# Window-attention phase: order of work inside the per-group step on the Pool and TensorE queues, by group parity

A Trainium2 kernel in raw Bass, reviewed for correctness before it was run.

## The reference

~~~python
import numpy as np
import jax
import jax.numpy as jnp
def _softmax(x, axis=-1):
    return jax.nn.softmax(x, axis=axis)
def _gelu(x):
    return jax.nn.gelu(x, approximate=True)
def _silu(x):
    return jax.nn.silu(x)
def _sigmoid(x):
    return jax.nn.sigmoid(x)
def _layernorm(x, axis=-1, eps=1e-05):
    m = jnp.mean(x, axis=axis, keepdims=True)
    v = jnp.var(x, axis=axis, keepdims=True)
    return (x - m) / jnp.sqrt(v + eps)
def _scatter_add(tgt, idx, src, axis=0):
    return tgt.at[idx].add(src)
def _segment_sum(src, seg, n):
    return jax.ops.segment_sum(src, seg, n)
kernel_name = 'mk_conv_preact_d2_conv_nchw256_r2_c597e8'
def setup_inputs(seed: int=0):
    np.random.seed(seed)
    _w = jnp.asarray
    def _rec_inputs():
        import jax
        import jax.numpy as jnp
        _gk = jax.random.key(seed)
        x = -8.268e-05 + 0.9999 * jax.random.normal(jax.random.fold_in(_gk, 1), (4, 128, 112, 112), jnp.float32)
        return x
    x = _rec_inputs()
    def _L0_conv_setup():
        import jax, jax.numpy as jnp
        import numpy as np
        WIN = 8
        HEADS = 8
        LN_EPS = 1e-05
        key = jax.random.key(seed)
        ks = jax.random.split(key, 4)
        B, C, H, W = (4, 128, 112, 112)
        x = jax.random.normal(ks[0], (B, C, H, W), jnp.float32)
        ln_gamma = jnp.ones((C,), jnp.float32)
        ln_beta = jnp.zeros((C,), jnp.float32)
        s_in = float(np.sqrt(6.0 / (C + 3 * C)))
        w_qkv = jax.random.uniform(ks[1], (3 * C, C), jnp.float32, -s_in, s_in)
        b_qkv = jnp.zeros((3 * C,), jnp.float32)
        s_out = float(np.sqrt(6.0 / (C + C)))
        w_out = jax.random.uniform(ks[2], (C, C), jnp.float32, -s_out, s_out)
        b_out = jnp.zeros((C,), jnp.float32)
        return {'x': x, 'ln_gamma': ln_gamma, 'ln_beta': ln_beta, 'w_qkv': w_qkv, 'b_qkv': b_qkv, 'w_out': w_out, 'b_out': b_out}
    _L0_conv_all = _L0_conv_setup()
    _L0_conv_in = {k: v for k, v in _L0_conv_all.items() if k in ('ln_gamma', 'ln_beta', 'w_qkv', 'b_qkv', 'w_out', 'b_out')}
    del _L0_conv_all
    def _L1_conv_setup():
        import jax, jax.numpy as jnp
        import numpy as np
        B, C, H, W = (8, 128, 32, 32)
        NH = 8
        CM = 1024
        EPS = 1e-05
        def _repbn(x, g, b, m, v, alpha):
            bn = (x - m) * jax.lax.rsqrt(v + EPS) * g + b
            return bn + alpha * x
        key = jax.random.key(seed)
        ks = jax.random.split(key, 16)
        n = lambda k, s: jax.random.normal(k, s, dtype=jnp.float32) * 0.02
        return {'x': jax.random.normal(ks[0], (B, C, H, W), dtype=jnp.float32), 'Wqkv': n(ks[1], (C, 3 * C)), 'bqkv': n(ks[2], (3 * C,)), 'dw_w': n(ks[3], (C, 1, 3, 3)), 'dw_b': n(ks[4], (C,)), 'Wproj': n(ks[5], (C, C)), 'bproj': n(ks[6], (C,)), 'bn1_g': jnp.ones((C,), jnp.float32), 'bn1_b': jnp.zeros((C,), jnp.float32), 'bn1_m': n(ks[7], (C,)), 'bn1_v': jax.random.uniform(ks[8], (C,), dtype=jnp.float32) + 0.5, 'alpha1': jnp.ones((1,), jnp.float32), 'Wfc1': n(ks[9], (C, CM)), 'bfc1': n(ks[10], (CM,)), 'Wfc2': n(ks[11], (CM, C)), 'bfc2': n(ks[12], (C,)), 'bn2_g': jnp.ones((C,), jnp.float32), 'bn2_b': jnp.zeros((C,), jnp.float32), 'bn2_m': n(ks[13], (C,)), 'bn2_v': jax.random.uniform(ks[14], (C,), dtype=jnp.float32) + 0.5, 'alpha2': jnp.ones((1,), jnp.float32)}
    _L1_conv_all = _L1_conv_setup()
    _L1_conv_in = {k: v for k, v in _L1_conv_all.items() if k in ('Wqkv', 'bqkv', 'dw_w', 'dw_b', 'Wproj', 'bproj', 'bn1_g', 'bn1_b', 'bn1_m', 'bn1_v', 'alpha1', 'Wfc1', 'bfc1', 'Wfc2', 'bfc2', 'bn2_g', 'bn2_b', 'bn2_m', 'bn2_v', 'alpha2')}
    del _L1_conv_all
    return {'x': x, 'L0_conv_ln_gamma': _L0_conv_in['ln_gamma'], 'L0_conv_ln_beta': _L0_conv_in['ln_beta'], 'L0_conv_w_qkv': _L0_conv_in['w_qkv'], 'L0_conv_b_qkv': _L0_conv_in['b_qkv'], 'L0_conv_w_out': _L0_conv_in['w_out'], 'L0_conv_b_out': _L0_conv_in['b_out'], 'L1_conv_Wqkv': _L1_conv_in['Wqkv'], 'L1_conv_bqkv': _L1_conv_in['bqkv'], 'L1_conv_dw_w': _L1_conv_in['dw_w'], 'L1_conv_dw_b': _L1_conv_in['dw_b'], 'L1_conv_Wproj': _L1_conv_in['Wproj'], 'L1_conv_bproj': _L1_conv_in['bproj'], 'L1_conv_bn1_g': _L1_conv_in['bn1_g'], 'L1_conv_bn1_b': _L1_conv_in['bn1_b'], 'L1_conv_bn1_m': _L1_conv_in['bn1_m'], 'L1_conv_bn1_v': _L1_conv_in['bn1_v'], 'L1_conv_alpha1': _L1_conv_in['alpha1'], 'L1_conv_Wfc1': _L1_conv_in['Wfc1'], 'L1_conv_bfc1': _L1_conv_in['bfc1'], 'L1_conv_Wfc2': _L1_conv_in['Wfc2'], 'L1_conv_bfc2': _L1_conv_in['bfc2'], 'L1_conv_bn2_g': _L1_conv_in['bn2_g'], 'L1_conv_bn2_b': _L1_conv_in['bn2_b'], 'L1_conv_bn2_m': _L1_conv_in['bn2_m'], 'L1_conv_bn2_v': _L1_conv_in['bn2_v'], 'L1_conv_alpha2': _L1_conv_in['alpha2']}
def reference(x, L0_conv_ln_gamma, L0_conv_ln_beta, L0_conv_w_qkv, L0_conv_b_qkv, L0_conv_w_out, L0_conv_b_out, L1_conv_Wqkv, L1_conv_bqkv, L1_conv_dw_w, L1_conv_dw_b, L1_conv_Wproj, L1_conv_bproj, L1_conv_bn1_g, L1_conv_bn1_b, L1_conv_bn1_m, L1_conv_bn1_v, L1_conv_alpha1, L1_conv_Wfc1, L1_conv_bfc1, L1_conv_Wfc2, L1_conv_bfc2, L1_conv_bn2_g, L1_conv_bn2_b, L1_conv_bn2_m, L1_conv_bn2_v, L1_conv_alpha2):
    import jax
    import jax.numpy as jnp
    def _L0_conv_ref(x, ln_gamma, ln_beta, w_qkv, b_qkv, w_out, b_out):
        import jax, jax.numpy as jnp
        import numpy as np
        WIN = 8
        HEADS = 8
        LN_EPS = 1e-05
        B, C, H, W = x.shape
        w = WIN
        h = HEADS
        d = C // h
        T = w * w
        xb = jnp.transpose(x, (0, 2, 3, 1))
        win = xb.reshape(B, H // w, w, W // w, w, C)
        win = win.transpose(0, 1, 3, 2, 4, 5).reshape(-1, T, C)
        mu = jnp.mean(win, axis=-1, keepdims=True)
        var = jnp.var(win, axis=-1, keepdims=True)
        xn = (win - mu) * jax.lax.rsqrt(var + LN_EPS) * ln_gamma + ln_beta
        qkv = xn @ w_qkv.T + b_qkv
        q, k, v = jnp.split(qkv, 3, axis=-1)
        def to_heads(t):
            return t.reshape(t.shape[0], T, h, d).transpose(0, 2, 1, 3)
        q, k, v = (to_heads(q), to_heads(k), to_heads(v))
        scale = 1.0 / np.sqrt(d)
        scores = jnp.einsum('nhqd,nhkd->nhqk', q * scale, k)
        attn = jax.nn.softmax(scores, axis=-1)
        o = jnp.einsum('nhqk,nhkd->nhqd', attn, v)
        o = o.transpose(0, 2, 1, 3).reshape(-1, T, C)
        o = o @ w_out.T + b_out
        out = o.reshape(B, H // w, W // w, w, w, C)
        out = out.transpose(0, 1, 3, 2, 4, 5).reshape(B, H, W, C)
        return jnp.transpose(out, (0, 3, 1, 2))
    def _L1_conv_ref(x, Wqkv, bqkv, dw_w, dw_b, Wproj, bproj, bn1_g, bn1_b, bn1_m, bn1_v, alpha1, Wfc1, bfc1, Wfc2, bfc2, bn2_g, bn2_b, bn2_m, bn2_v, alpha2):
        import jax, jax.numpy as jnp
        import numpy as np
        B, C, H, W = (8, 128, 32, 32)
        NH = 8
        CM = 1024
        EPS = 1e-05
        def _repbn(x, g, b, m, v, alpha):
            bn = (x - m) * jax.lax.rsqrt(v + EPS) * g + b
            return bn + alpha * x
        b, c, h, w = x.shape
        n = h * w
        hd = c // NH
        scale = hd ** (-0.5)
        t = x.reshape(b, c, n).transpose(0, 2, 1)
        qkv = (t @ Wqkv + bqkv).reshape(b, n, 3, NH, hd).transpose(2, 0, 3, 1, 4)
        q, k, v = (qkv[0], qkv[1], qkv[2])
        q = jax.nn.relu(q) * scale
        k = jax.nn.relu(k)
        ctx = jnp.einsum('bhnd,bhne->bhde', k, v)
        out = jnp.einsum('bhnd,bhde->bhne', q, ctx)
        out = out.transpose(0, 2, 1, 3).reshape(b, n, c)
        img = out.transpose(0, 2, 1).reshape(b, c, h, w)
        img = jax.lax.conv_general_dilated(img, dw_w, (1, 1), 'SAME', feature_group_count=c)
        img = img + dw_b[None, :, None, None]
        out = img.reshape(b, c, n).transpose(0, 2, 1)
        out = out @ Wproj + bproj
        t = _repbn(t + out, bn1_g, bn1_b, bn1_m, bn1_v, alpha1)
        ff = jax.nn.gelu(t @ Wfc1 + bfc1, approximate=False) @ Wfc2 + bfc2
        t = _repbn(t + ff, bn2_g, bn2_b, bn2_m, bn2_v, alpha2)
        return t.transpose(0, 2, 1).reshape(b, c, h, w)
    def _gn(v, G=32, eps=1e-05):
        B_, C_, H_, W_ = v.shape
        g = v.reshape(B_, G, C_ // G, H_, W_)
        m = jnp.mean(g, axis=(2, 3, 4), keepdims=True)
        s = jnp.var(g, axis=(2, 3, 4), keepdims=True)
        return ((g - m) / jnp.sqrt(s + eps)).reshape(v.shape)
    def _ln_c(v, eps=1e-06):
        m = jnp.mean(v, axis=1, keepdims=True)
        s = jnp.var(v, axis=1, keepdims=True)
        return (v - m) / jnp.sqrt(s + eps)
    def _ln_t(v, eps=1e-05):
        m = jnp.mean(v, axis=-1, keepdims=True)
        s = jnp.var(v, axis=-1, keepdims=True)
        return (v - m) / jnp.sqrt(s + eps)
    def _to_tokens(v):
        B_, C_, H_, W_ = v.shape
        return v.reshape(B_, C_, H_ * W_).transpose(0, 2, 1)
    def _from_tokens(t, like):
        B_, C_, H_, W_ = like.shape
        return t.transpose(0, 2, 1).reshape(B_, C_, H_, W_)
    x = x + _L0_conv_ref(_gn(x), L0_conv_ln_gamma, L0_conv_ln_beta, L0_conv_w_qkv, L0_conv_b_qkv, L0_conv_w_out, L0_conv_b_out)
    x = x + _L1_conv_ref(_gn(x), L1_conv_Wqkv, L1_conv_bqkv, L1_conv_dw_w, L1_conv_dw_b, L1_conv_Wproj, L1_conv_bproj, L1_conv_bn1_g, L1_conv_bn1_b, L1_conv_bn1_m, L1_conv_bn1_v, L1_conv_alpha1, L1_conv_Wfc1, L1_conv_bfc1, L1_conv_Wfc2, L1_conv_bfc2, L1_conv_bn2_g, L1_conv_bn2_b, L1_conv_bn2_m, L1_conv_bn2_v, L1_conv_alpha2)
    return x
_drawn_inputs = setup_inputs
def setup_inputs(seed=0):
    import zlib
    import numpy as np
    out = dict(_drawn_inputs(seed))
    spreads = {'L0_conv_ln_gamma': (1.0, 0.6),
     'L0_conv_ln_beta': (0.0, 0.1),
     'L0_conv_b_qkv': (0.0, 0.1),
     'L0_conv_b_out': (0.0, 0.1),
     'L1_conv_bn1_g': (1.0, 0.2),
     'L1_conv_bn1_b': (0.0, 0.1),
     'L1_conv_bn2_g': (1.0, 0.2),
     'L1_conv_bn2_b': (0.0, 0.398)}
    factors = {'L1_conv_dw_b': 8.0,
     'L1_conv_bproj': 3.263,
     'L1_conv_bn1_m': 6.448,
     'L1_conv_bfc1': 8.0,
     'L1_conv_bfc2': 7.736,
     'L1_conv_bn2_m': 8.0}
    for name, (base, spread) in spreads.items():
        noise = np.random.default_rng([zlib.crc32(name.encode()), seed]).standard_normal(out[name].shape)
        drawn = base * np.exp(spread * noise) if base else spread * noise
        out[name] = jnp.asarray(drawn.astype(out[name].dtype))
    for name, factor in factors.items():
        out[name] = (out[name] * factor).astype(out[name].dtype)
    return out
~~~

## The kernel before

This version passed the check below.

Parts that the change does not touch are left out, as marked.

~~~python
from contextlib import ExitStack
import numpy as np
import concourse.bass as bass
from concourse import mybir
F32 = mybir.dt.float32
BF16 = mybir.dt.bfloat16
F32R = mybir.dt.float32r
ALU = mybir.AluOpType
ACT = mybir.ActivationFunctionType
AX = mybir.AxisListType
P = 128
NIMG, C, H, W = 4, 128, 112, 112
HW = H * W
WIN, NH, HD = 8, 8, 16
STRIP_ROWS = WIN
STRIPS = H // STRIP_ROWS
STRIP = STRIP_ROWS * W
GROUP_PAIRS = (4, 3)
GROUP_FIRST = (0, 4)
GROUPS = 2 * STRIPS
NG = NIMG * GROUPS
QUADS = 4
VCOLS = 2 * (HD + 1)
BLOCK_ROWS = 4
BLOCK = BLOCK_ROWS * W
BLOCKS = H // BLOCK_ROWS
NB = NIMG * BLOCKS
CM = 1024
NF = CM // P
QUADS_D = BLOCKS // 4
GN_STRIP = 12
GN_LEAD = 3
SPLIT_J = (0, 1, 2, 3, 4, 5, 6, 7)
NS = len(SPLIT_J)
FC1_BANKS = 3
FC2_LAG = 4
CTX_LAG = 2
X0_FLIGHT = 7
X0_AHEAD = 4
QUAD = P // QUADS
STRIP_PARTS = ((0, 4 * P), (4 * P, STRIP - 4 * P))
NP = len(STRIP_PARTS)
BIAS_BANKS = (0, 1, 7, 0)
QW = W + 2
RING = 4 * BLOCK_ROWS + 2
KV_CHUNKS = ((0, 2), (2, 2), (4, 2), (6, 1))
TAPS = [(dy, dx) for dy in range(3) for dx in range(3)]
NTAP = len(TAPS)
GN_EPS, LN_EPS, BN_EPS = 1e-5, 1e-5, 1e-5
VEC = ["gamma", "beta", "bq", "bk", "bout", "dwb", "bproj", "g1", "b1", "m1", "v1", "a1", "bfc2",
       "g2", "b2", "m2", "v2", "a2", "mask_lo", "mask_hi", "bv", "blq"]
NVEC = len(VEC)
WMATS = ["wq", "wk", "wv", "wout", "lwq", "lwk", "lwv", "wproj"]
CMATS = ["ident", "gmat", "cmask", "bias_lk", "bias_lv"]
def build(nc, x_d, vec_d, fc1b_d, dw_d, wm_d, cm_d, w1_d, w2_d, sel_d, out_d):
    with ExitStack() as ctx:
        def sb(name, shape, dt=F32, stack=ctx):
            return stack.enter_context(nc.sbuf_tensor(name, shape, dt))
        def sem(name):
            return ctx.enter_context(nc.semaphore(name))
        x1_d = nc.dram_tensor("x1", (NIMG, C, HW), F32, kind="Internal").ap()
# ... lines 62 to 101 left out
        PAR = ["bq_s", "bk_lo", "bk_hi", "s1", "B1", "cb", "s2", "B2", "r1", "r2", "K1", "K2"]
# ... lines 103 to 149 left out
        quad_banks = ctx.enter_context(nc.psum_tensor("quad_banks", [P, QUADS, 512], F32))
        bank = [quad_banks[:, n, :] for n in range(QUADS)] + \
               [ctx.enter_context(nc.psum_tensor(f"bank{n}", [P, 512], F32)) for n in range(QUADS, 8)]
# ... lines 153 to 251 left out
        NCONST = 5 + QUADS
# ... lines 253 to 309 left out
        def _(sp):
# ... lines 311 to 316 left out
                load_x0(s)
            for dst, src in ((vec, vec_d), (fc1b, fc1b_d), (dw, dw_d), (wm, wm_d), (cm, cm_d)):
                sp.dma_start(dst[:], src).then_inc(consts_loaded, 16)
            for j in range(QUADS):
                sp.dma_start(sel_f[32 * j:32 * j + 32, :], sel_d[:, 0:4 * P]).then_inc(consts_loaded, 16)
            for s in range(X0_AHEAD, STRIPS):
                load_x0(s)
            sp.dma_start(w1f[:], w1_d).then_inc(late_loaded, 16)
            sp.dma_start(w2[:], w2_d).then_inc(late_loaded, 16)
            def load_xs(i, n):
                sp.dma_start(xs[:], x_d[i + 1, :, bass.ds(n * STRIP, STRIP)]).then_inc(xs_loaded, 16)
            def swap_strip(i, s):
                S = i * STRIPS + s
                sp.wait_ge(x1_summed, S + 1)
                hold(sp)
                sp.dma_start(x1_d[i, :, bass.ds(s * STRIP, STRIP)],
                             ximg[:, bass.ds(s * STRIP, STRIP)]).then_inc(x1_stored, 16)
                sp.wait_ge(x1_stored, S * 16 + 16)
                hold(sp)
                if not (isinstance(s, int) and S == 0):
                    sp.wait_ge(xb_loaded, S * 16)
                hold(sp)
                src = x_d[i + 1] if i + 1 < NIMG else x1_d[0]
                sp.dma_start(ximg[:, bass.ds(s * STRIP, STRIP)],
                             src[:, bass.ds(s * STRIP, STRIP)]).then_inc(xb_loaded, 16)
            load_xs(0, 0)
            for i in range(NIMG):
                more = i + 1 < NIMG
                for n in range(1, GN_LEAD + 1):
                    if more:
                        sp.wait_ge(xs_done, i * STRIPS + n)
                        load_xs(i, n)
                if i > 0:
                    swap_strip(i - 1, STRIPS - 1)
                with sp.Fori(1, STRIPS - GN_LEAD) as s:
                    if more:
                        sp.wait_ge(xs_done, s + (i * STRIPS + GN_LEAD))
                        hold(sp)
                        load_xs(i, s + GN_LEAD)
                    swap_strip(i, s - 1)
                if i + 2 < NIMG:
                    sp.wait_ge(xs_done, (i + 1) * STRIPS)
                    load_xs(i + 1, 0)
                for s in range(STRIPS - GN_LEAD, STRIPS):
                    swap_strip(i, s - 1)
            swap_strip(NIMG - 1, STRIPS - 1)
            def load_next(i, h, sp_, base):
                s = h * 2 + sp_
                if not (isinstance(h, int) and base + h == 0):
                    sp.wait_ge(xl_loaded[sp_], (base + h) * 16)
                hold(sp)
                src = x1_d[i + 1] if i + 1 < NIMG else x1_d[0]
                sp.dma_start(ximg[:, bass.ds(s * STRIP, STRIP)],
                             src[:, bass.ds(s * STRIP, STRIP)]).then_inc(xl_loaded[sp_], 16)
            def freed_c(i, h):
                for sp_ in range(2):
                    sp.wait_ge(tstl_ready, h * (2 * NP) + (i * STRIPS + sp_ + 1) * NP)
                    hold(sp)
                    load_next(i, h, sp_, i * (STRIPS // 2))
            for i in range(NIMG):
                freed_c(i, 0)
                with sp.Fori(1, STRIPS // 2) as h:
                    freed_c(i, h)
            def store(i, b, bb, B):
                sp.wait_ge(y_ready, B + 1)
                hold(sp)
                sp.dma_start(out_d[i, :, bass.ds(b * BLOCK, BLOCK)], yb[:, bb, :]).then_inc(y_stored[bb], 16)
            for i in range(NIMG):
                with sp.Fori(0, STRIPS // 2) as h:
                    for sp_ in range(2):
                        for bb in range(2):
                            store(i, h * 4 + (sp_ * 2 + bb), bb, h * 4 + (i * BLOCKS + sp_ * 2 + bb))
                        if i + 1 < NIMG:
                            load_next(i, h, sp_, (NIMG + i) * (STRIPS // 2))
            for bb in range(2):
                sp.wait_ge(y_stored[bb], 16 * NIMG * STRIPS)
        @block.gpsimd
        def _(pool):
            g = nc.gpsimd
            g.memset(neghalf[:], -0.5).then_inc(ones_set, 1)
            g.memset(vx[:], 0.0).then_inc(ones_set, 1)
            g.memset(mx[:], 0.0).then_inc(ones_set, 1)
            pool.wait_ge(ones_set, 3)
            pool.wait_ge(par_sq, 2)
            g.tensor_tensor(par_("r1"), par_("s1"), neghalf[:, 0:1], ALU.pow).then_inc(par_chain, 1)
            g.tensor_tensor(par_("r2"), par_("s2"), neghalf[:, 0:1], ALU.pow).then_inc(par_chain, 1)
            def gn_coef(n, kinds):
                pool.wait_ge(gvar_ready, n + 1)
                hold(pool)
                for k, image in kinds:
                    m = g.tensor_tensor(gc[:, k, image, 0:1], gvar[:, k:k + 1], neghalf[:, 0:1], ALU.pow)
                m.then_inc(grs_ready, 1)
                pool.wait_ge(grs_ready, n + 1)
                for k, image in kinds:
                    m = g.tensor_scalar(gc[:, k, image, 1:2], gmv[:, k, 0:1], -1.0, gc[:, k, image, 0:1],
                                        ALU.mult, ALU.mult)
                m.then_inc(gcoef_ready, 1)
            def ln_rstd(G, gg):
                n = GROUP_PAIRS[gg]
                pool.wait_ge(lnmv_ready, G + 1)
                hold(pool)
                g.tensor_scalar_add(lnve[:, gg, 0:n], lnmv[:, gg, 0:n, 1], LN_EPS).then_inc(lnve_ready, 1)
                pool.wait_ge(lnve_ready, G + 1)
                g.tensor_tensor(lnrs[:, gg, 0:n], lnve[:, gg, 0:n], neghalf[:, 0:n], ALU.pow)\
                    .then_inc(lnrs_ready, 1)
            def xn_low(G, gg):
                n = P * GROUP_PAIRS[gg]
                pool.wait_ge(xn_ready, G + 1)
                g.tensor_tensor(xns[1][:, gg, 0:n], xn[:, gg, 0:n], xns[0][:, gg, 0:n].bitcast(F32),
                                ALU.subtract).then_inc(xnl_ready, 1)
            def cast_k(G, gg):
                n = GROUP_PAIRS[gg]
                pool.wait_ge(k_ready, G + 1)
                hold(pool)
                g.tensor_copy(k16[:, gg, 0:2 * n], kx[:, gg, 0:2 * n]).then_inc(k16_ready, 1)
            def cast_q(G, gg):
                n = GROUP_PAIRS[gg]
                pool.wait_ge(q_ready, G + 1)
                hold(pool)
                g.tensor_copy(q16[:, gg, 0:2 * n], qs[:, gg, 0:2 * n]).then_inc(q16_ready, 1)
            def prologue():
                ln_rstd(0, 0)
                xn_low(0, 0)
                ln_rstd(1, 1)
                cast_q(0, 0)
                cast_k(0, 0)
            def residual(G, s, gg):
                pool.wait_ge(ob_ready, G + 1)
                hold(pool)
                xw = windows(s, gg)
                g.tensor_tensor(xw, xw, by_window(ob[:, gg, :], gg), ALU.add).then_inc(x1_ready, 1)
            def step(G, i, s, gg, near):
                ng = 1 - gg
                if near(1):
                    xn_low(G + 1, ng)
                if near(-2):
                    residual(G - 2, strip_back(i, s)[1], gg)
                if near(2):
                    ln_rstd(G + 2, gg)
                if near(1):
                    cast_q(G + 1, ng)
                    cast_k(G + 1, ng)
                if at_norms(i, s) and gg == 0:
                    gn_coef(i + 1, norms_at(i))
            def epilogue():
                for gg in range(2):
                    residual(NG - 2 + gg, STRIPS - 1, gg)
            gn_coef(0, ((0, 0),))
            group_loop(pool, step, prologue, epilogue)
            pool.wait_ge(ob_ready, NG)
            g.memset(oring[:], 0.0).then_inc(oring_clear, 1)
            def low_pair(i, h):
                for sp in range(2):
                    for k, (c0, n) in enumerate(STRIP_PARTS):
                        pool.wait_ge(tsth_ready, h * (2 * NP) + (i * STRIPS * NP + sp * NP + k + 1))
                        hold(pool)
                        g.tensor_tensor(tstl[:, sp, c0:c0 + n], ximg[:, bass.ds((h * 2 + sp) * STRIP + c0, n)],
                                        tsth[:, sp, c0:c0 + n].bitcast(F32), ALU.subtract).then_inc(tstl_ready, 1)
            for i in range(NIMG):
                low_pair(i, 0)
                if i == 1:
                    gn_coef(NIMG + 1, ((1, NIMG - 1),))
                with pool.Fori(1, STRIPS // 2) as h:
                    low_pair(i, h)
            def step_d(Q, B, u, near, at):
                i, b = at(0)
                if isinstance(b, int) and b == BLOCKS - 4:
                    pool.wait_ge(tap_ready, (B + 1) * NTAP)
                    hold(pool)
                    g.memset(oring[:, 0, :], 0.0)
                    g.memset(oring[:, RING - 1, :], 0.0).then_inc(pad_ready, 1)
                for k, j in enumerate(SPLIT_J):
                    pool.wait_ge(hf_ready, B * NF + j + 1)
                    g.tensor_tensor(hl[:, k, :], hf[:, k, :], hh[:, k, :].bitcast(F32),
                                    ALU.subtract).then_inc(hl_ready, 1)
            block_loop(pool, step_d)
        @block.scalar
        def _(act):
            a = nc.scalar
            act.wait_ge(consts_loaded, 16 * NCONST)
            a.activation(pws[0][:], wm[:, 0:2, :], ACT.Copy).then_inc(weights_hi, 1)
            act.wait_ge(par_ready, 1)
            def late_high():
                act.wait_ge(late_scaled, 1)
                a.activation(w1s[0][:], w1f[:], ACT.Copy)
                a.activation(pjs[0][:], wmat("wproj"), ACT.Copy)
                for k, j in enumerate(SPLIT_J):
                    m = a.activation(w2s[0][:, k, :], w2[:, j, :], ACT.Copy)
                m.then_inc(late_hi, 1)
            def gn_apply(G, image, s, gg):
                if image > 0 and gg == 0:
                    act.wait_ge(xb_loaded, ((image - 1) * STRIPS + s + 1) * 16)
                    hold(act)
                a.activation(by_window(xg[:, gg, :], gg), windows(s, gg), ACT.Identity, bias=gc[:, 0, image, 1:2],
                             scale=gc[:, 0, image, 0:1]).then_inc(xg_ready, 1)
            def xn_evac(G, gg):
                n = P * GROUP_PAIRS[gg]
                act.wait_ge(xnt_mm, G + 1)
                a.activation(xn[:, gg, 0:n], bank[5][:, 0:n], ACT.Identity, bias=v("beta"),
                             scale=v("gamma"))
                a.activation(xns[0][:, gg, 0:n], bank[5][:, 0:n], ACT.Identity, bias=v("beta"),
                             scale=v("gamma")).then_inc(xn_ready, 1)
            def q_evac(G, gg):
                n = P * GROUP_PAIRS[gg]
                act.wait_ge(q_mm, G + 1)
                a.activation(qs[:, gg, 0:n // 64].rearrange("p w q -> p (w q)"), bank[7][:, 0:n], ACT.Identity,
                             bias=par_("bq_s"), scale=float(HD) ** -0.5).then_inc(q_ready, 1)
            def k_evac(G, gg):
                n = P * GROUP_PAIRS[gg]
                act.wait_ge(k_mm, G + 1)
                kp = bank[4][:, 0:n].rearrange("p (w k) -> p w k", k=64)
                a.activation(kx[:, gg, 0:n // 64, 0, :], kp, ACT.Identity, bias=par_("bk_lo"),
                             scale=v("mask_lo"))
                a.activation(kx[:, gg, 0:n // 64, 1, :], kp, ACT.Identity, bias=par_("bk_hi"),
                             scale=v("mask_hi")).then_inc(k_ready, 1)
            def exps(G, gg):
                n = P * GROUP_PAIRS[gg]
                act.wait_ge(st_mm, G + 1)
                a.activation(prob[:, :, 0:n // 64].rearrange("p j w q -> p j (w q)"), quad_banks[:, :, 0:n], ACT.Exp)\
                    .then_inc(prob_ready, 1)
            def ot_evac(G, gg):
                n = P * GROUP_PAIRS[gg]
                act.wait_ge(ot_mm, G + 1)
                a.activation(ot[:, gg, 0:n], bank[4][:, 0:n], ACT.Identity, bias=v("bv")).then_inc(ot_ready, 1)
            def ob_evac(G, gg):
                n = P * GROUP_PAIRS[gg]
                act.wait_ge(out_mm, G + 1)
                a.activation(ob[:, gg, 0:n], bank[4][:, 0:n], ACT.Identity, bias=v("bout"))\
                    .then_inc(ob_ready, 1)
            def prologue():
                act.wait_ge(gcoef_ready, 1)
                gn_apply(0, 0, 0, 0)
                gn_apply(1, 0, 0, 1)
                xn_evac(0, 0)
                gn_apply(2, 0, 1, 0)
                q_evac(0, 0)
                k_evac(0, 0)
                xn_evac(1, 1)
            def step(G, i, s, gg, near):
                ng = 1 - gg
                if near(-2):
                    ot_evac(G - 2, gg)
                    ob_evac(G - 2, gg)
                if near(3):
                    if at_norms(i, s) and gg == 1:
                        act.wait_ge(gcoef_ready, i + 2)
                    gn_apply(G + 3, *strip_after(i, s, 1 + gg), ng)
                if near(1):
                    q_evac(G + 1, ng)
                    k_evac(G + 1, ng)
                exps(G, gg)
                if near(2):
                    xn_evac(G + 2, gg)
                if i == 0 and at_norms(i, s) and gg == 0:
                    late_high()
            def epilogue():
                for gg in range(2):
                    ot_evac(NG - 2 + gg, gg)
                    ob_evac(NG - 2 + gg, gg)
            group_loop(act, step, prologue, epilogue)
            def high_part(i, h, sp, k):
                s = h * 2 + sp
                c0, n = STRIP_PARTS[k]
                if k == 0:
                    if i == 0:
                        act.wait_ge(xb_loaded, ((NIMG - 1) * STRIPS + s + 1) * 16)
                    else:
                        act.wait_ge(xl_loaded[sp], ((i - 1) * (STRIPS // 2) + h + 1) * 16)
                    hold(act)
                a.activation(tsth[:, sp, c0:c0 + n], ximg[:, bass.ds(s * STRIP + c0, n)], ACT.Copy)\
                    .then_inc(tsth_ready, 1)
            def strip_c(S, sp, ahead):
                for cc, (_, n) in enumerate(KV_CHUNKS):
# ... lines 590 to 982 left out
                taps_ahead(4, 5)
                if near(1):
                    mix(B + 1, *at(1))
                taps_ahead(5, 6)
                if near(-1):
                    finish(B - 1, at(-1)[0], Q * 2 + (u - 1) // 2, (u + 1) % 2, near(-3))
                if near(1):
                    t1_low(B + 1, (u + 1) % 2)
                    skip(B + 1, at(1)[1], (u + 1) % 2, near(-1))
                taps_ahead(6, NTAP)
            dve.wait_ge(gpar_ready, 2)
            context_masked(NIMG - 1)
            for k in range(3):
                q_low(k, k % 2, n=k)
            taps(0, 0, 0, NTAP, 0, first=True)
            q_low(3, 1, n=3)
            dve.wait_ge(fc1i_mm, 1)
            d.tensor_tensor(fc1i[:], bank[0][:, 0:NF * NIMG].rearrange("p (j i) -> p j i", i=NIMG),
                            fc1b[:].unsqueeze(2).to_broadcast([P, NF, NIMG]), ALU.add).then_inc(fc1i_ready, 1)
            dw_low(0)
            taps(1, 1, 0, 4, 0)
            mix(0, 0, 0)
            taps(1, 1, 4, NTAP, 0)
            t1_low(0, 0)
            skip(0, 0, 0, False)
            block_loop(dve, step_d)
            finish(NB - 1, NIMG - 1, NIMG * STRIPS - 1, 1, True)
        @block.tensor
        def _(pe):
            mm = nc.tensor.matmul
            tr = nc.tensor.transpose
            pe.wait_ge(consts_loaded, 16 * NCONST)
            pe.wait_ge(consts_cast, 1)
            mm(bank[7][:, 0:1], wmat("wproj"), v("dwb"), start=True, stop=True).then_inc(cb_mm, 1)
            pe.wait_ge(scale_ready, 1)
            mm(bank[6][:, 0:2 * P], obc[:, 2, :], obc[:, 0:2, :].rearrange("p a b -> p (a b)"), start=True, stop=True)\
                .then_inc(scale_mm, 1)
            pe.wait_ge(weights_lo, 1)
            def group_means(n, kinds, b):
                k0, k1 = kinds[0][0], kinds[-1][0] + 1
                pe.wait_ge(gmv_ready, n + 1)
                mm(bank[b][:, 440 + 2 * k0:440 + 2 * k1], cmat("gmat"), mv[:, k0:k1, :].rearrange("p k c -> p (k c)"),
                   start=True, stop=True).then_inc(gmean_mm, 1)
            def group_variances(n, kinds, b):
                k0, k1 = kinds[0][0], kinds[-1][0] + 1
                pe.wait_ge(gdev_ready, n + 1)
                mm(bank[b][:, 444 + k0:444 + k1], cmat("gmat"), gdev[:, k0:k1], start=True, stop=True)\
                    .then_inc(gvar_mm, 1)
            def ln_transpose(G, gg):
                pe.wait_ge(xg_ready, G + 1)
                for t in range(GROUP_PAIRS[gg]):
                    m = tr(bank[5][:, P * t:P * t + P], xg[:, gg, P * t:P * t + P], cmat("ident"))
                m.then_inc(xt_mm, 1)
            def ln_back(G, gg):
                pe.wait_ge(xc_ready, G + 1)
                for t in range(GROUP_PAIRS[gg]):
                    m = tr(bank[5][:, P * t:P * t + P], xc[:, gg, P * t:P * t + P], cmat("ident"))
                m.then_inc(xnt_mm, 1)
            def split_mm(out, w, x, start=True, stop=True):
                mm(out, w[0], x[0], start=start, stop=False)
                mm(out, w[1], x[0], start=False, stop=False)
                return mm(out, w[0], x[1], start=False, stop=stop)
            def project_k(G, gg):
                n = P * GROUP_PAIRS[gg]
                split_mm(bank[4][:, 0:n], [w[:, 1, :] for w in pws], [x[:, gg, 0:n] for x in xns])\
                    .then_inc(k_mm, 1)
            def project_q(G, gg):
                n = P * GROUP_PAIRS[gg]
                split_mm(bank[7][:, 0:n], [w[:, 0, :] for w in pws], [x[:, gg, 0:n] for x in xns])\
                    .then_inc(q_mm, 1)
            def project_v(G, gg):
                for w in range(2 * GROUP_PAIRS[gg]):
                    for e in range(2):
                        m = mm(bank[6][64 * e:64 * e + 64, 64 * w:64 * w + 64], xn[:, gg, 64 * w:64 * w + 64],
                               wvs[:, e, :], start=True, stop=True)
                m.then_inc(v_mm, 1)
            def quad_rows(j):
                return slice(32 * j, 32 * j + 32)
            def score_rows(G, gg, reuse):
                pe.wait_ge(q16_ready, G + 1)
                pe.wait_ge(k16_ready, G + 1)
                if reuse:
                    pe.wait_ge(prob_ready, G)
                for w in range(2 * GROUP_PAIRS[gg]):
                    t, w2 = w // 2, w % 2
                    for j in range(QUADS):
                        m = mm(bank[j][64 * w2:64 * w2 + 64, P * t:P * t + P], q16[quad_rows(j), gg, w, :],
                               k16[quad_rows(j), gg, w, :, :].rearrange("p s k -> p (s k)"), start=True, stop=True)
                m.then_inc(smax_mm, 1)
            def transpose_maxima(G, gg):
                pe.wait_ge(max_ready, G + 1)
                tr(bank[6][:, 448:512].bitcast(BF16), mx[:, gg, :], ident16[:]).then_inc(mt_mm, 1)
            def score_cols(G, gg):
                pe.wait_ge(mt_ready, G + 1)
                for t in range(GROUP_PAIRS[gg]):
                    for j in range(QUADS):
                        mm(bank[j][:, P * t:P * t + P], sel16[quad_rows(j), t, :], mt16[quad_rows(j), gg, :],
                           start=(t == 0), stop=True, skip_group_check=True)
                for w in range(2 * GROUP_PAIRS[gg]):
                    for s in range(2):
                        for j in range(QUADS):
                            m = mm(bank[j][64 * s:64 * s + 64, 64 * w:64 * w + 64], kx[quad_rows(j), gg, w, s, :],
                                   qs[quad_rows(j), gg, w, :], start=False, stop=True, skip_group_check=True)
                m.then_inc(st_mm, 1)
            def attend(G, gg, h):
                for t in range(2 * h, min(2 * h + 2, GROUP_PAIRS[gg])):
                    for j in range(QUADS):
                        for q in range(4):
                            c, w = (t % 2) * QUADS * VCOLS + j * VCOLS, 2 * t + q // 2
                            m = mm(bank[6 + h][32 * q:32 * q + 32, c:c + VCOLS],
                                   prob[:, j, w, 32 * (q % 2):32 * (q % 2) + 32], vx[:, gg, w, j, :],
                                   start=True, stop=True)
                m.then_inc(pv_mm, 1)
            def out_transpose(G, gg):
                pe.wait_ge(oh_ready[0], G + 1)
                pe.wait_ge(oh_ready[1], G + 1)
                for t in range(GROUP_PAIRS[gg]):
                    m = tr(bank[4][:, P * t:P * t + P], oh[:, gg, P * t:P * t + P], cmat("ident"))
                m.then_inc(ot_mm, 1)
            def out_project(G, gg):
                n = P * GROUP_PAIRS[gg]
                pe.wait_ge(ot_ready, G + 1)
                mm(bank[4][:, 0:n], wmat("wout"), ot[:, gg, 0:n], start=True, stop=True).then_inc(out_mm, 1)
            def prologue():
                ln_transpose(0, 0)
                ln_back(0, 0)
                pe.wait_ge(xn_ready, 1)
                ln_transpose(1, 1)
                pe.wait_ge(xnl_ready, 1)
                project_q(0, 0)
                project_k(0, 0)
                ln_back(1, 1)
            def step(G, i, s, gg, near):
                ng = 1 - gg
                norms = at_norms(i, s) and gg == 0
                score_rows(G, gg, near(-1))
                if near(-2):
                    out_transpose(G - 2, gg)
                if near(-1):
                    pe.wait_ge(v_ready, G)
                    attend(G - 1, ng, 1)
                if near(2):
                    pe.wait_ge(xn_ready, G + 2)
                    ln_transpose(G + 2, gg)
                if near(-2):
                    out_project(G - 2, gg)
                if near(-1):
                    attend(G - 1, ng, 0)
                if norms:
                    group_means(i + 1, norms_at(i), 6)
                    group_variances(i + 1, norms_at(i), 6)
                transpose_maxima(G, gg)
                if near(1):
                    pe.wait_ge(xnl_ready, G + 2)
                    if near(-1):
                        pe.wait_ge(oh_ready[1], G)
                    project_q(G + 1, ng)
                    if near(-2):
                        pe.wait_ge(ob_ready, G - 1)
                    project_k(G + 1, ng)
                score_cols(G, gg)
                if near(-1):
                    pe.wait_ge(oh_ready[0], G)
                project_v(G, gg)
                if near(2):
                    ln_back(G + 2, gg)
            def epilogue():
                pe.wait_ge(ob_ready, NG - 2)
                out_transpose(NG - 2, 0)
                pe.wait_ge(prob_ready, NG)
                pe.wait_ge(v_ready, NG)
                attend(NG - 1, 1, 1)
                out_project(NG - 2, 0)
                attend(NG - 1, 1, 0)
                pe.wait_ge(ob_ready, NG - 1)
                out_transpose(NG - 1, 1)
                out_project(NG - 1, 1)
            group_means(0, ((0, 0),), 6)
            group_variances(0, ((0, 0),), 6)
            group_loop(pe, step, prologue, epilogue)
            NK = len(KV_CHUNKS)
            def lkv(i, S, sp, cc):
                t0, n = KV_CHUNKS[cc]
                for t in range(n):
                    c = slice(P * (t0 + t), P * (t0 + t) + P)
                    for k, (x, w) in enumerate(((tsth, lws[0]), (tsth, lws[1]), (tstl, lws[0]))):
                        w = w[:, i]
                        if cc % 2 == 0 and t == 0 and k == 2:
                            pe.wait_ge(tstl_ready, S * NP + cc // 2 + 1)
                        m = mm(bank[2 + cc][:, 2 * P * t:2 * P * t + 2 * P], x[:, sp, c],
                               w.rearrange("p a b -> p (a b)"), start=(k == 0), stop=(k == 2))
                m.then_inc(kv_mm, 1)
            def contexts(i, S, sp, first=False, last=False):
                pe.wait_ge(krel_ready, S * NK + NK)
                for cc, (_, n) in enumerate(KV_CHUNKS):
                    for t in range(n):
                        for j in range(QUADS):
                            c = slice(QUAD * j, QUAD * j + QUAD)
                            m = mm(bank[6 + i % 2][c, 0:QUAD], kv[:, sp, cc, t, 0, c], kv[:, sp, cc, t, 1, c],
                                   start=(first and cc == 0 and t == 0), stop=(last and cc == NK - 1 and t == n - 1),
                                   skip_group_check=True)
                m.then_inc(ctx_mm, 1)
            def strip_c(i, s, sp):
                S = i * STRIPS + s
                start = isinstance(s, int) and s == 0
                for cc in range(NK):
                    if cc % 2 == 0:
                        pe.wait_ge(tsth_ready, S * NP + cc // 2 + 1)
                    if not (start and i == 0):
                        pe.wait_ge(kv_ready, S * NK + cc - NK + 1)
                    lkv(i, S, sp, cc)
                    if cc == CTX_LAG - 1:
                        if not start:
                            if isinstance(s, int) and s == 1 and i > 1:
                                pe.wait_ge(ctxm_ready, i * 3 - 3)
                            contexts(i, S - 1, 1 - sp, first=(isinstance(s, int) and s == 1))
                        elif i > 0:
                            contexts(i - 1, S - 1, 1 - sp, last=True)
            def norm_bias(i, b):
                pe.wait_ge(fold_ready, i * 3 + 3)
                k = WMATS.index("lwk")
                mm(bank[b][:, 0:2 * P], obc[:, i, :], wm[:, k:k + 2, :].rearrange("p a b -> p (a b)"),
                   start=True, stop=True)
                mm(bank[b][:, 2 * P:2 * P + 1], wmat("lwq"), gc[:, 1, i, 1:2], start=True, stop=True)\
                    .then_inc(bias_mm, 1)
            pe.wait_ge(ob_ready, NG)
            for i in range(NIMG - 1):
                norm_bias(i, BIAS_BANKS[i])
            for i in range(NIMG):
                strip_c(i, 0, 0)
                strip_c(i, 1, 1)
                with pe.Fori(1, STRIPS // 2) as h:
                    for sp in range(2):
                        strip_c(i, h * 2 + sp, sp)
                if i == 0:
                    group_means(NIMG + 1, ((1, NIMG - 1),), 7)
                    group_variances(NIMG + 1, ((1, NIMG - 1),), 7)
                    pe.wait_ge(gvar_ready, NIMG + 2)
                if i == 1:
                    norm_bias(NIMG - 1, BIAS_BANKS[NIMG - 1])
            contexts(NIMG - 1, NIMG * STRIPS - 1, 1, last=True)
            def lq(Q, u, B, image, b, n=4):
                if u % 2 == 0:
                    pe.wait_ge(xl_loaded[u % 4 // 2], ((NIMG - 1) * QUADS_D + Q + u // 4 + 1) * 16)
                    hold(pe)
                mm(bank[n][:, 0:BLOCK], lwq[:, image, :], ximg[:, bass.ds(b * BLOCK, BLOCK)], start=True, stop=True)\
                    .then_inc(lq_mm, 1)
            def attention_out(B, image, bb, n=4):
                pe.wait_ge(ql_ready, B + 1)
                split_mm(bank[n][:, 0:BLOCK], [c[:, image, :] for c in ctxs], [qh[:, bb, :], ql[:, bb, :]])\
                    .then_inc(o_mm, 1)
            def project(B, reuse=True):
                pe.wait_ge(dwl_ready, B + 1)
                if reuse:
                    pe.wait_ge(xw_ready, B)
                split_mm(bank[3][:, 0:BLOCK], [w[:] for w in pjs], [dwh[:], dwl[:]])\
                    .then_inc(proj_mm, 1)
            def fc1(B, u, j, reuse):
                if reuse:
                    pe.wait_ge(hf_ready, B * NF + j - fc1_reuse(u, j) + 1)
                if j == 0:
                    pe.wait_ge(t1l_ready, B + 1)
                split_mm(fc1_bank(u, j), [x[:, P * j:P * j + P] for x in w1s], [t1h[:, u % 2, :], t1l[:, u % 2, :]])\
                    .then_inc(h_mm, 1)
            def fc2(B, bb, j):
                out = bank[6 + bb][:, 0:BLOCK]
                first, last = j == 0, j == NF - 1
                k = SPLIT_J.index(j)
                pe.wait_ge(hl_ready, B * NS + k + 1)
                m = split_mm(out, [w[:, k, :] for w in w2s], [hh[:, k, :], hl[:, k, :]], start=first, stop=last)
                if last:
                    m.then_inc(ff_mm, 1)
            def step_d(Q, B, u, near, at):
                bb = u % 2
# ... lines 1257 to 1296 left out
_HEAD_ORDER = np.concatenate([np.arange(HD) + HD * (j + 4 * s) for j in range(QUADS) for s in range(2)])
# ... lines 1298 to 1308 left out
def kernel(**inputs):
# ... lines 1310 to 1349 left out
    args = [nc.dram_tensor(k, t.shape, mybir.dt.from_np(t.dtype), kind="ExternalInput").ap()
            for k, t in arrays.items()]
    args.append(nc.dram_tensor("y_out", (NIMG, C, HW), F32, kind="ExternalOutput").ap())
# ... lines 1353 to 1356 left out
~~~

## The change

The change reorders two queues in the software-pipelined attention step. On Pool, the even group computes the layer-norm reciprocal deviation for G+2 before the residual add of G-2, so the normalisation chain starts sooner. On TensorE, the odd group issues the output transpose of G-2 before the score matmuls of G, so ScalarE can begin evacuating it while TensorE would otherwise wait for the bf16 casts of q and k. The arithmetic, buffers and semaphore totals stay the same.

~~~diff
--- before.py
+++ after.py
@@ -448,11 +448,13 @@
             def step(G, i, s, gg, near):
                 ng = 1 - gg
                 if near(1):
                     xn_low(G + 1, ng)
+                if gg == 0 and near(2):
+                    ln_rstd(G + 2, gg)
                 if near(-2):
                     residual(G - 2, strip_back(i, s)[1], gg)
-                if near(2):
+                if gg == 1 and near(2):
                     ln_rstd(G + 2, gg)
                 if near(1):
                     cast_q(G + 1, ng)
                     cast_k(G + 1, ng)
@@ -1114,11 +1116,14 @@
                 ln_back(1, 1)
             def step(G, i, s, gg, near):
                 ng = 1 - gg
                 norms = at_norms(i, s) and gg == 0
-                score_rows(G, gg, near(-1))
+                if gg == 0:
+                    score_rows(G, gg, near(-1))
                 if near(-2):
                     out_transpose(G - 2, gg)
+                if gg == 1:
+                    score_rows(G, gg, near(-1))
                 if near(-1):
                     pe.wait_ge(v_ready, G)
                     attend(G - 1, ng, 1)
                 if near(2):
~~~

## The check

The check is the build for the chip, then a run in the instruction-level simulator with its race detector on. The run must end, and the outputs must be finite and agree with the reference within bounds. The ways it can end:

A. it passes
B. a data race: two accesses to the same memory (SBUF, PSUM or DRAM) that nothing orders, a PSUM bank conflict among them
C. a semaphore race: a wait that different increments can meet, or an increment or clear that is not ordered with a wait and can change what the wait sees
D. deadlock or hang: instructions wait on each other for ever, whether the build finds the cycle, the simulator stops, or the run times out
E. NaN or inf turns up in an output or on the way
F. wrong values: finite, but they differ from the reference by more than the check allows
G. a read of memory that was never written or still holds another tile's data, or an access out of bounds
H. the build refuses the kernel: no space, an operand or instruction that the hardware rules do not allow, or a check of the builder such as low-precision accumulation
I. the chip stops the program with an error

## The review, before the run

**bank[4], odd steps (least trusted).** Four producers share this bank: `project_k`, `out_transpose`, `out_project`, and the epilogue copies of the last two. `project_k(G)` runs in TensorE step G-1. ScalarE's `k_evac(G)` then reads `bank[4][:, 0:n]` twice and increments `k_ready`. The next writer is `out_transpose(G-2)` in step G.

`out_transpose` waits only on `oh_ready[0]` and `oh_ready[1]`, which are about its source `oh`. It has no wait for the bank itself.

In the old order, `score_rows(G)` came first with `pe.wait_ge(k16_ready, G + 1)`. Pool's `cast_k(G)` raises that count only after waiting `k_ready >= G + 1`. The wait therefore also proved that `k_evac(G)` had left bank 4. `prob_ready >= G` in the same function proved it a second way, since `exps(G-1)` follows `k_evac(G)` on ScalarE.

In the new odd step both waits come after the transpose. Take G=3:
- In step 2, `project_k(3)` writes `bank[4][:, 0:384]`.
- TensorE then waits `mt_ready >= 3`, `oh_ready[0] >= 2` and `xc_ready >= 5`.
- In step 3, `out_transpose(1, 1)` waits both `oh_ready >= 2`, already met in step 2, and writes `bank[4][:, 0:384]`.
- `k_evac(3)` reads those same columns.

Could one of those waits carry the order indirectly? The VectorE code is not shown, so its possible sources are examined.
- The maxima and `oh(1)` depend on TensorE work issued before `project_k(3)`.
- `xc(4)` needs `xt_mm` and `lnrs_ready >= 5`. Pool's `ln_rstd(4)` is in step 2, ahead of `cast_k(3)`.
- Later Pool work in step 3 cannot be behind `xc(4)`: `xn_low(4)` needs `ln_back(4)`, and `residual(1)` needs this very transpose.
- On ScalarE, the work from `k_evac(3)` on is `exps(2)` and then `xn_evac(4)`, which itself needs `ln_back(4)`. VectorE has no visible reason to wait on `k_ready` or `prob_ready`.

So nothing visible orders the write after the read. It recurs at every odd G from 3 to 111. About a hundred small matmuls in `score_cols`, `project_v` and `ln_back` lie between, so in simulated time the read probably finishes first and the values may be right. Elapsed time is not an ordering. The Trainium skill, page "PSUM — Partial Sum Buffer", says a TensorE write and a ScalarE read of one bank and quadrant at once is a collision that the hardware does not arbitrate.

**bank[7] and banks 0–3.** `attend(G-1, ng, 1)` overwrites bank 7 after `q_evac(G)`. It still follows `score_rows`, whose `q16_ready` wait covers it. Banks 0–3 keep their `prob_ready` wait before the scores. Safe.

**Even steps.** `score_rows` still precedes `out_transpose`. Safe. The epilogue transposes run after the last `score_rows`, with `ob_ready` waits. Safe.

**Pool move.** `ln_rstd(G+2)` keeps its own waits `lnmv_ready >= G+3` and `lnve_ready >= G+3`, and its order among the other `ln_rstd` calls is unchanged, so the counts hold. `lnve` and `lnrs` are indexed by `gg`, with the same producer wait.

`ob` reuse is still covered. `out_project(G-2)` follows `k16_ready >= G+1`, and `cast_k(G)` comes after `residual(G-3)` and `residual(G-4)` on Pool.

**Deadlock.** `out_transpose` adds no unmet wait, because `project_q` and `project_v` in step G-1 already required both `oh_ready` counts. For Pool, a cycle would need VectorE to wait for `residual(G-2)` before the statistics of G+2 in an even step. Strips complete on odd groups, so that is unlikely, though hidden.

**Counts, shapes, numerics.** Each call still runs once per group, increments are unchanged, and no operand, dtype or slice changed. No new uninitialised read appears.

Chances: A 10%, B 82%, C 1%, D 4%, E 0.5%, F 1%, G 0.5%, H 0.5%, I 0.5%.

Forecast: B

## The result

The version failed with a data race.

~~~text
PsumBankConflict: PSUM bank conflict (core 0): PE WRITE(bank4) and the earlier Activation READ(bank4) both use PSUM bank 4, partitions 0-31, and nothing orders them: the earlier instruction is Activation instruction #31 and engine PE is only synchronized with Activation instructions through #27. Two engines may not access one 2048-byte PSUM bank within the same 32-partition quadrant at the same time, reads included and whether or not their bytes overlap (here partitions 0-127 on Activation and 0-127 on PE): the bank is one single-ported RAM per partition and the hardware does not arbitrate. On trn2 the NEFF runs to completion and NRT reports TRAINIUM_NC_ERROR_TYPE_PSUM_COLLISION (NRT_EXEC_COMPLETED_WITH_ERR, code 1004), a colliding read can return corrupted data and a colliding Activation or DVE write is mostly dropped; measured for every pairing of a PE write, an Activation read or write and a DVE read or write in one block, clean across quadrants and across banks. Order the two with a semaphore wait, or put them on different banks. (neuron-cc's scheduler fences such pairs, in a pass concourse does not run; Tile serializes the accesses to each PSUM bank.)
Prior Instruction I-3403 : ACT Activation out=[dt.float32@kx_set+1088:[[2048, 128], [128, 6], [1, 64]]] in=[dt.float32@bank4_set:[[512, 128], [1, 384]], dt.float32@par_set+2:[[16, 128], [1, 1]], dt.float32@vec_set+19:[[22, 128], [1, 1]], 0] func=ActivationFunctionType.Identity  update:S[k_ready]++1
Current Instruction I-12435 :  PE Matmult wait:S[oh_ready1]>=R[PE_tmp_12211] out=[dt.float32@bank4_set:[[512, 128], [1, 128]]] in=[dt.float32@cm_set:[[640, 128], [1, 128]], dt.float32@oh_set+512:[[1024, 128], [1, 128]]] start_tensor_calc=True stop_tensor_calc=True is_transpose=True tile_size=(128, 128) tile_position=(0, 0) 
~~~

## The repair

A later version passed the same check. Against the failing version:

~~~diff
--- before.py
+++ after.py
@@ -1114,18 +1114,20 @@
                 project_q(0, 0)
                 project_k(0, 0)
                 ln_back(1, 1)
             def step(G, i, s, gg, near):
                 ng = 1 - gg
                 norms = at_norms(i, s) and gg == 0
                 if gg == 0:
                     score_rows(G, gg, near(-1))
                 if near(-2):
+                    if gg == 1:
+                        pe.wait_ge(k_ready, G + 1)
                     out_transpose(G - 2, gg)
                 if gg == 1:
                     score_rows(G, gg, near(-1))
                 if near(-1):
                     pe.wait_ge(v_ready, G)
                     attend(G - 1, ng, 1)
                 if near(2):
                     pe.wait_ge(xn_ready, G + 2)
                     ln_transpose(G + 2, gg)
~~~

## Why

**The place.** The tool reports a TensorE write of bank 4 against an earlier ScalarE read. Its operands identify both calls.

- The read takes `[1, 384]` columns of bank 4, with its bias at `par_set+2` (`bk_lo` is entry 1 of `PAR`, `bk_hi` entry 2) and its scale at `vec_set+19` (`mask_hi`). It updates `k_ready`. This is the second activation of `k_evac` for a three-pair group, so `gg` is 1.
- The write is a transpose with source `oh_set+512` and a wait on `oh_ready1`. It is the first `tr` of `out_transpose` with `gg` 1 and `t` 0.

**The trip.** Counting only activations on ScalarE:

- The `pws[0]` cast is #1, and the prologue ends at #11.
- Steps 0 and 1 make seven each, which reaches #25.
- Step 2 has `ot_evac(0)` #26, `ob_evac(0)` #27, `gn_apply(5)` #28, `q_evac(3)` #29 and `k_evac(3)` #30 and #31.

The tool's "#31" is therefore the last read of `k_evac(3)`. Its "only synchronized ... through #27" is `ob_evac(0)`. TensorE learned of that one in step 2 at `pe.wait_ge(ob_ready, G - 1)`, before `project_k(3)`. The write belongs to step 3, `out_transpose(1, 1)`. This assumes that the tool numbers activations alone; both of its numbers fit.

**The order that was lost.** In step 2 TensorE writes bank 4 with `project_k(3)`, and ScalarE's `k_evac(3)` reads it. In step 3 the first writer of bank 4 is `out_transpose(1, 1)`. Its own waits, on `oh_ready[0]` and `oh_ready[1]`, concern only its source.

Before the change, `score_rows(G)` came first with `pe.wait_ge(k16_ready, G + 1)`. Pool's `cast_k(G)` raises that count only after `pool.wait_ge(k_ready, G + 1)`, so the scores' wait also freed the bank. `pe.wait_ge(prob_ready, G)` did so a second time, since `exps(G-1)` follows `k_evac(G)` on ScalarE. The change put the odd transpose ahead of both waits. VectorE's code is left out, but the tool's #27 shows that it supplied no other path.

**The repair.** The added lines are:

`if gg == 1:` and `pe.wait_ge(k_ready, G + 1)`

`k_ready` is raised once per group, on the second activation of `k_evac`, so `k_evac(G)` brings it to `G + 1`. The wait is met only when the last read of the bank has completed, and the first read precedes it in ScalarE's queue. This cures the fault, because the increment sits on the reading instruction itself.

It adds no cycle. In code order, `project_k(G)` and its `k_mm` stand in TensorE step G-1, and `k_evac(G)` in ScalarE step G-1. The new wait stands in TensorE step G, so the waiter comes after both. The version before the change already needed `k_evac(G)` at the head of that same step, through `k16_ready`. The repaired version passed.

Even steps need no such wait, since `score_rows` still precedes their transpose. The repair keeps the odd transpose ahead of the scores, and waits for the evacuation instead of Pool's casts.

**What has nothing to do with it.** The Pool move of `ln_rstd` and the `if gg == 0` placement of `score_rows` stand unchanged in the version that passed.

**Not settled.** The message covers one pair. By the code shown, the same lack of order recurs at every odd G from 3 to 111. No output comparison is shown, so whether the values were also wrong is unknown.

## On a chip

Yes, if the two accesses overlap: the Trainium skill, page "PSUM — Partial Sum Buffer", says that a TensorE write against a ScalarE read in one bank and quadrant raises a collision error (status 1004) and mostly gives the reader wrong data, here the k values. In program order 100 matmuls and transposes lie between `project_k(3)` and this transpose, so an overlap may be rare, but nothing in the code forbids it; it was not run on a chip.

## The review in hindsight

The forecast and the cause were right. The deciding step was to separate what a wait says about a source from what it says about the destination: "`out_transpose` waits only on `oh_ready[0]` and `oh_ready[1]`, which are about its source `oh`. It has no wait for the bank itself." The review then found which moved waits had ordered the bank before, `k16_ready` and `prob_ready`. It worked G=3 through, the trip that the tool's instruction numbers count out to.

It also tried to close the suspicion through `mt_ready`, `oh_ready` and `xc_ready` and found no path, and it refused to take elapsed time for an order.

One small flaw is in its inventory: "Four producers share this bank: `project_k`, `out_transpose`, `out_project`, and the epilogue copies of the last two." The epilogue copies are the same calls. The later writers of bank 4 shown, `lkv` through `bank[2 + cc]`, and `lq` and `attention_out` through their default `n=4`, go unmentioned. That did not touch the conclusion.

## What to carry to other kernels

When a call moves ahead of another on one queue, list every wait that it used to stand behind, and ask what each proved about its destination as well as its operands. A wait inside a neighbouring function may be the only thing that frees a shared PSUM bank. If it moves away, wait on a semaphore that the last reading instruction itself raises, as the repair does with `k_ready`, and check whether another engine also reads or writes the bank. Work that merely lies between the two accesses orders nothing.
